# A change to a kernel

A Trainium2 kernel in raw Bass. Each change is traced through the code before it is run; then its result is given, and at the end why.

## The inputs

From the reference program:

~~~python
kernel_name = 'mk_sandwich_d2_jaxref_r8_be8f3e'
~~~

The reference program's inputs, by name, type and shape:

~~~text
L0_attn_x: float32 [4, 1024, 128]
L0_attn_Wqkv: float32 [384, 128]
L0_attn_Wout: float32 [128, 128]
L0_ffn_w_ln1: float32 [128]
L0_ffn_Wq: float32 [128, 1024]
L0_ffn_Wkva: float32 [128, 48]
L0_ffn_Wkvb: float32 [16, 512]
L0_ffn_Wo: float32 [1024, 128]
L0_ffn_w_ln2: float32 [128]
L0_ffn_Wgate: float32 [128, 8]
L0_ffn_expert_bias: float32 [8]
L0_ffn_Wg: float32 [8, 128, 64]
L0_ffn_Wu: float32 [8, 128, 64]
L0_ffn_Wd: float32 [8, 64, 128]
L0_ffn_sWg: float32 [1, 128, 64]
L0_ffn_sWu: float32 [1, 128, 64]
L0_ffn_sWd: float32 [1, 64, 128]
L1_attn_w_qkv: float32 [128, 384]
L1_ffn_U1: float32 [128, 32]
L1_ffn_V1: float32 [32, 512]
L1_ffn_b1: float32 [512]
L1_ffn_U2: float32 [512, 32]
L1_ffn_V2: float32 [32, 128]
L1_ffn_b2: float32 [128]
~~~

## The kernel

This version passes the check below. Parts that the changes do not touch are left out, as marked.

~~~python
from contextlib import ExitStack
import concourse.bass as bass
from concourse import mybir
import numpy as np
P = 128
F32 = mybir.dt.float32
BF16 = mybir.dt.bfloat16
ALU = mybir.AluOpType
ACT = mybir.ActivationFunctionType
AX_X = mybir.AxisListType.X
BATCH, T, C = 4, 1024, 128
TOK = BATCH * T
TILES = TOK // P
CH = 512
CT = CH // P
# ... lines 16 to 19 left out
ITEMS = BATCH * NQ
# ... lines 21 to 25 left out
BASE = 1
# ... lines 27 to 30 left out
EXPERTS, TOPK, INNER = 8, 2, 64
PAIRS = EXPERTS // 2
# ... lines 33 to 66 left out
def build(nc, ins, consts, out):
    stack = ExitStack()
    with stack:
# ... lines 70 to 82 left out
        def wait_alone(eng, semaphore, value, *others):
            pairs = [(x, v + BASE if isinstance(v, int) else eng.to_reg(v + BASE))
                     for x, v in ((semaphore, value), *others)]
            eng.wait_ge(semaphore, BASE + 1)
            for x, v in pairs:
                eng.wait_ge(x, v)
# ... lines 89 to 92 left out
        km_d = scratch("km_d", [BATCH, 3, MD, T], BF16)
# ... lines 94 to 108 left out
        ps = stack.enter_context(nc.psum_tensor("ps", [P, 8, UNIT], F32))
# ... lines 110 to 116 left out
        kterm_d = [scratch(f"kterm{c}_d", [BATCH, 2 * MD, T], BF16) for c in range(3)]
# ... lines 118 to 145 left out
        with nc.Block() as block:
# ... lines 147 to 166 left out
            def _(pe):
# ... lines 168 to 173 left out
                for half in range(2):
                    for h in range(8):
                        hh = 8 * half + h
                        mm = nc.tensor.matmul(ps[:, 1 + half, 0:C], w_sb["wkvb_z"][:, hh, :],
# ... lines 178 to 180 left out
            def _(dve):
                dve.wait_ge(fold_mm, 1 + BASE)
                for half in range(2):
                    for qd in range(2):
                        nc.vector.tensor_copy(
                            wabs[:, half, qd, :, :],
                            ps[:, 0, (half * 8 + qd * 4) * LAT:(half * 8 + qd * 4 + 4) * LAT]
# ... lines 188 to 191 left out
        def tiles_of(res, b, u):
            return res[:, bass.ds((b * HALVES + u) * CT, CT), :]
        class Norm:
# ... lines 195 to 219 left out
            def apply(self, dve, b, u, src, dst):
                dve.wait_ge(self.s_rstd, 2 * b + u + 1 + BASE)
                for t in range(CT):
                    i = nc.vector.tensor_scalar(dst[:, t, :], src[:, t, :], self.mv[:, u, t, 0:1],
                                                self.rstd[:, u, t:t + 1], ALU.subtract, ALU.mult)
                i.then_inc(self.s_out, 1)
        class RootMean:
# ... lines 227 to 236 left out
            def squares(self, act, b, u, src):
                used = act.to_reg(2 * b + BASE)
                act.wait_ge(self.s_go, 1 + BASE)
                act.wait_ge(self.s_ve, used)
                for t in range(CT):
                    i = nc.scalar.activation(self.junk[:, u, t, :], src[:, t, :], ACT.Square, scale=float(C) ** -0.5,
                                             accum_out=self.ms[:, u, t:t + 1])
                i.then_inc(self.s_ms, 1)
# ... lines 245 to 250 left out
            def apply(self, act, b, u, src, dst, dst_free):
                wait_alone(act, self.s_rinv, 2 * b + u + 1, dst_free)
                for t in range(CT):
                    i = nc.scalar.activation(dst[:, t, :], src[:, t, :], ACT.Copy, scale=self.rinv[:, u, t:t + 1])
                i.then_inc(self.s_out, 1)
# ... lines 256 to 259 left out
        def run_chunks(eng, body, front=(), rest=None):
            for step in front:
                step(0, 0)
            with eng.Fori(0, BATCH - 1) as b:
                body(b, 0, (b, 1))
                body(b, 1, (b + 1, 0))
                if rest is not None:
                    rest(b)
            body(BATCH - 1, 0, (BATCH - 1, 1))
            body(BATCH - 1, 1, None)
            if rest is not None:
                rest(BATCH - 1)
        def project_heads8(name, wq, wk, wv):
# ... lines 273 to 280 left out
            s_T = sem(name + "_T")
# ... lines 282 to 290 left out
            with nc.Block() as block:
                @block.vector
                def _(dve):
# ... lines 294 to 296 left out
                    with dve.Fori(0, BATCH) as b:
                        for u in range(2):
                            norm.stats(dve, b, u, tiles_of(x_res, b, u))
                        for u in range(2):
                            dve.wait_ge(s_T, 2 * b + BASE)
                            norm.apply(dve, b, u, tiles_of(x_res, b, u), xn[:, u, :, :])
# ... lines 303 to 314 left out
                def _(pool):
                    with pool.Fori(0, BATCH) as b:
# ... lines 317 to 324 left out
                def _(pe):
                    with pe.Fori(0, BATCH) as b:
                        for u in range(2):
                            pe.wait_ge(norm.s_out, 2 * b + u + 1 + BASE)
                            pe.wait_ge(s_xT, 2 * b + BASE)
                            transpose_chunk(u, xn[:, u, :, :]).then_inc(s_T, 1)
# ... lines 331 to 342 left out
                def _(act):
                    with act.Fori(0, BATCH) as b:
                        for u in range(2):
                            act.wait_ge(s_T, 2 * b + u + 1 + BASE)
# ... lines 347 to 359 left out
                def _(sp):
                    sp.wait_ge(s_pad, 2 + BASE)
                    with sp.Fori(0, BATCH) as b:
# ... lines 363 to 374 left out
                    for u in range(2):
                        sp.wait_ge(s_st[u], 16 * 7 * BATCH + BASE)
        def attention(name, scale, latent, has_max, clip):
# ... lines 378 to 411 left out
            def clear(eng, slots, done):
                for s in slots:
                    eng.memset(q_buf[:, s, 0:6 * T].bitcast(F32), 0.0).then_inc(done, 1)
# ... lines 415 to 418 left out
            def m_events(n, t, last):
                k = t + LEAD
                off, k = 1 + k // UNITS, k % UNITS
                if last is not None and last + off >= ITEMS:
# ... lines 423 to 428 left out
            def run_items(eng, item, first=None, rest=None):
                if first is not None:
                    first()
                item(0, 0, 0)
                with eng.Fori(0, BATCH - 1) as b:
                    for i in range(1, NQ + 1):
                        item(b, i, None)
                for i in range(1, NQ):
                    item(BATCH - 1, i, (BATCH - 1) * NQ + i)
                if rest is not None:
                    rest()
            def count_of(eng, b, i):
                if isinstance(b, int):
                    return b * NQ + i
                count = eng.alloc_register()
                eng.reg_mov(count, b * NQ + i)
                return eng.snap(count, donate=True, min_val=i, max_val=(BATCH - 2) * NQ + i)
            with nc.Block() as block:
                @block.sync
                def _(sp):
                    def load(b, i, off):
# ... lines 450 to 466 left out
                        else:
                            seq = b + (i + off) // NQ
                            quad = (i + off) % NQ
                            for pr in range(2):
                                for t in range(6):
                                    sp.dma_start(qs[64 * pr + 8 * t:64 * pr + 8 * t + 8, s, 0, pr:QUAD:2, :],
                                                 q8_d[bass.ds(n, 1), pr, QTERM[t], :, :, :]
                                                 .rearrange("n d h t -> (n d) h t")).then_inc(s_ld[s], 16)
                                for t0, cnt in ((0, 3), (3, 2), (5, 1)):
                                    sp.dma_start(
                                        qs[64 * pr + 8 * t0:64 * pr + 8 * (t0 + cnt), s, 1, 0:2, :],
                                        k8_d[bass.ds(n, 1), pr, 0:cnt, :, :, :]
                                        .rearrange("n c d h t -> (n c d) h t")).then_inc(s_ld[s], 16)
                            if has_max:
                                for pr in range(2):
                                    sp.dma_start(qs[64 * pr + 48:64 * pr + 51, s, 0, pr:QUAD:2, :],
                                                 qs[51:54, s, 0, pr:QUAD:2, :])\
# ... lines 484 to 487 left out
                    def maxima(b, i, off):
# ... lines 489 to 500 left out
                        else:
                            for pr in range(2):
                                sp.dma_start(qs[64 * pr + 48:64 * pr + 51, s, 0, pr:QUAD:2, :],
                                             mx_d[bass.ds(n, 1), :, :, :]
                                             .rearrange("n c (a r) t -> (n c) a r t", r=2)[:, :, pr, :])\
                                    .then_inc(s_mrow[s], 16)
                    def take_off_rows(half):
                        for s in (2 * half, 2 * half + 1):
                            for pr in range(2):
                                sp.dma_start(qs[64 * pr + 48:64 * pr + 51, s, 1, 0:2, :],
                                             minus_one.rearrange("p (a t) -> p a t", a=2))\
                                    .then_inc(s_oneld[half], 16)
# ... lines 513 to 526 left out
                    def item(b, i, last):
                        n = b * NQ + i
                        if last is None or last + 2 < ITEMS:
# ... lines 530 to 533 left out
                        if has_max and (last is None or last + 1 < ITEMS):
# ... lines 535 to 667 left out
                def _(dve):
# ... lines 669 to 722 left out
                    def item(b, i, last):
                        n = count_of(dve, b, i)
                        for t in range(UNITS):
# ... lines 726 to 731 left out
                            if has_max:
                                for off, k in m_events(None, t, last):
                                    reduce_unit(n, i, off, k)
                                if t == UNITS - LEAD + 1 and (last is None or last + 1 < ITEMS):
# ... lines 736 to 739 left out
        def finish_heads8(name, wo):
# ... lines 741 to 748 left out
            s_T = sem(name + "_T")
# ... lines 750 to 757 left out
            with nc.Block() as block:
                @block.sync
                def _(sp):
                    def load(b, u, ahead):
                        sp.wait_ge(s_T, 8 * b + 4 * u + 1 + BASE)
# ... lines 763 to 767 left out
                def _(pe):
                    pe.sem_inc(s_T, CT + 1)
                    if wo is not None:
                        pe.sem_inc(s_T2, 2)
                    def turn_outputs(b, u):
                        pe.wait_ge(s_ld[u], 16 * (b + 1) + BASE)
                        for t in range(CT):
# ... lines 775 to 778 left out
                            i.then_inc(s_T, 1)
                    def body(b, u, ahead):
                        if wo is not None:
                            pe.wait_ge(s_on, 8 * b + 4 * u + 4 + CT + BASE)
                            pe.wait_ge(s_c2, 2 * b + BASE)
                            transpose_chunk(2 + u, on[:, u, :, :]).then_inc(s_T2, 1)
                        if ahead is not None:
                            turn_outputs(*ahead)
                        if wo is not None:
                            pe.wait_ge(s_c2, 2 * b + u + 1 + BASE)
                            pe.wait_ge(s_yc, 2 * b + BASE)
                            for t in range(CT):
                                i = nc.tensor.matmul(ps[:, 4 + u, t * P:(t + 1) * P],
                                                     onT[:, u, t * P:(t + 1) * P], wo, start=True, stop=True)
                            i.then_inc(s_y, 1)
                    run_chunks(pe, body, (turn_outputs,))
                @block.scalar
                def _(act):
                    def body(b, u, ahead):
                        act.wait_ge(s_T2, 2 * b + u + 3 + BASE)
                        act.wait_ge(s_y, 2 * b + BASE)
                        nc.scalar.activation(onT[:, u, :], ps[:, 2 + u, :], ACT.Copy).then_inc(s_c2, 1)
                        act.wait_ge(s_y, 2 * b + u + 1 + BASE)
                        act.wait_ge(s_res, 2 * b + u + 1 + BASE)
                        nc.scalar.activation(y[:, u, :, :].rearrange("p a b -> p (a b)"), ps[:, 4 + u, :],
                                             ACT.Copy).then_inc(s_yc, 1)
                    if wo is not None:
                        run_chunks(act, body)
# ... lines 807 to 810 left out
                def _(dve):
                    dve.sem_inc(s_on, CT)
                    dve.sem_inc(s_res, 2)
                    def normalise(b, u):
                        if wo is not None:
                            dve.wait_ge(s_T2, 2 * b + u + 1 + BASE)
                        for t in range(CT):
                            dve.wait_ge(s_T, 8 * b + 4 * u + t + 2 + CT + BASE)
# ... lines 819 to 827 left out
                    def statistics(b, u):
                        if wo is not None:
# ... lines 830 to 832 left out
                        norm.stats(dve, b, u, (y if wo is not None else on)[:, u, :, :])
                    def body(b, u, ahead):
                        if wo is None:
                            statistics(b, u)
                        if u == 1 and wo is None:
                            add(b, 0)
                        if ahead is not None:
                            normalise(*ahead)
                        if u == 1 and wo is not None:
                            add(b, 0)
                        if wo is not None:
                            statistics(b, u)
                    def add(b, u):
                        src = (y if wo is not None else on)[:, u, :, :]
                        norm.apply(dve, b, u, src, src)
                        dve.wait_ge(norm.s_out, 2 * b + u + 1 + BASE)
                        nc.vector.tensor_tensor(tiles_of(x_res, b, u), tiles_of(x_res, b, u), src, ALU.add)\
                            .then_inc(s_res, 1)
                    run_chunks(dve, body, (normalise,), lambda b: add(b, 1))
        def project_latent():
# ... lines 853 to 855 left out
            rms = RootMean(name + "rm")
            xr = work(2, CT, C)
# ... lines 858 to 870 left out
            s_T = sem(name + "_T")
# ... lines 872 to 891 left out
            def step_ahead(j, ahead, at):
                if ahead is not None and j in at:
                    at[j](*ahead)
            with nc.Block() as block:
                @block.vector
                def _(dve):
# ... lines 898 to 902 left out
                    def statistics(b, u):
                        norm.stats(dve, b, u, tiles_of(x_res, b, u))
                    def apply(b, u):
                        dve.wait_ge(rms.s_out, 2 * b + BASE)
                        dve.wait_ge(s_xst[u], 16 * b + BASE)
                        norm.apply(dve, b, u, tiles_of(x_res, b, u), xx[:, u, :, :])
# ... lines 909 to 913 left out
                    def jobs(b, u, ahead):
# ... lines 915 to 919 left out
                        for j in range(JOBS):
# ... lines 921 to 934 left out
                            if old is not None:
                                third_part(b, *old)
                            step_ahead(j, ahead, {0: statistics, 1: apply})
# ... lines 938 to 940 left out
                    run_chunks(dve, jobs, (statistics, apply), drain)
                @block.gpsimd
                def _(pool):
                    pool.sem_inc(rms.s_go, 1)
# ... lines 945 to 952 left out
                    def jobs(b, u, ahead):
                        for j in range(JOBS):
# ... lines 955 to 964 left out
                            if old is not None:
                                first_rest(b, *old)
                            step_ahead(j, ahead, {0: lambda b, u: norm.inverse(pool, b, u),
                                                  2: lambda b, u: rms.inverse(pool, b, u)})
                    run_chunks(pool, jobs, (lambda b, u: norm.inverse(pool, b, u),
                                            lambda b, u: rms.inverse(pool, b, u)),
                               lambda b: first_rest(b, 1, JOBS - 1))
                @block.tensor
                def _(pe):
                    pe.sem_inc(s_mm, JOBS)
                    def turn(b, u):
                        pe.wait_ge(rms.s_out, 2 * b + u + 1 + BASE)
                        pe.wait_ge(s_xT, 2 * b + BASE)
                        transpose_chunk(u, xr[:, u, :, :]).then_inc(s_T, 1)
# ... lines 979 to 1003 left out
                def _(act):
                    def squares(b, u):
                        act.wait_ge(norm.s_out, 2 * b + u + 1 + BASE)
                        rms.squares(act, b, u, xx[:, u, :, :])
                    def apply(b, u):
                        rms.apply(act, b, u, xx[:, u, :, :], xr[:, u, :, :], (s_T, 2 * b))
                    def copy_turned(b, u):
                        act.wait_ge(s_T, 2 * b + u + 1 + BASE)
# ... lines 1012 to 1019 left out
                    def jobs(b, u, ahead):
                        for j in range(JOBS):
# ... lines 1022 to 1027 left out
                            if old is not None:
                                second_part(b, *old)
                            step_ahead(j, ahead, {1: squares, 3: apply, 5: copy_turned})
                    run_chunks(act, jobs, (squares, apply, copy_turned), lambda b: second_part(b, 1, JOBS - 1))
                @block.sync
                def _(sp):
# ... lines 1034 to 1066 left out
                    for u in range(2):
                        sp.wait_ge(s_vst[u], 16 * BATCH + BASE)
                        sp.wait_ge(s_xst[u], 16 * BATCH + BASE)
                    for j in range(JOBS):
                        sp.wait_ge(s_st[j], 16 * stores(j) * 2 * BATCH + BASE)
        x2_res = v_buf[:, :, :].rearrange("p a b -> p (a b)").rearrange("p (t c) -> p t c", c=C)
        def finish_latent():
# ... lines 1074 to 1082 left out
            s_T = sem(name + "_T")
# ... lines 1084 to 1089 left out
            with nc.Block() as block:
                @block.sync
                def _(sp):
                    def load(b, u, ahead):
                        sp.wait_ge(s_T, 8 * b + 4 * u + 1 + BASE)
# ... lines 1095 to 1103 left out
                def _(pe):
                    pe.sem_inc(s_T, CT + 1)
                    pe.sem_inc(s_T2, 3)
                    def turn_outputs(b, u):
                        pe.wait_ge(s_ld[u], 16 * (b + 1) + BASE)
                        for t in range(CT):
# ... lines 1110 to 1113 left out
                            i.then_inc(s_T, 1)
                    def body(b, u, ahead):
                        pe.wait_ge(s_on, 8 * b + 4 * u + 4 + 2 + BASE)
                        pe.wait_ge(s_c2, 4 * b + BASE)
                        for half in range(2):
                            for t in range(CT):
                                i = nc.tensor.transpose(ps[:, 2 + 2 * u + half, t * P:(t + 1) * P],
                                                        on[:, u, t, half * P:(half + 1) * P], identity[:, :])
                            i.then_inc(s_T2, 1)
                        if ahead is not None:
                            turn_outputs(*ahead)
                        pe.wait_ge(s_c2, 4 * b + 2 * u + 2 + BASE)
                        pe.wait_ge(s_x2, 2 * b + u + 1 + BASE)
                        for t in range(CT):
                            for half in range(2):
                                i = nc.tensor.matmul(ps[:, 6 + u, t * P:(t + 1) * P],
                                                     onT[:, u, half, t * P:(t + 1) * P], wout_m[:, half, :],
                                                     start=(half == 0), stop=(half == 1))
                        i.then_inc(s_y, 1)
                    run_chunks(pe, body, (turn_outputs,))
                @block.scalar
                def _(act):
                    def body(b, u, ahead):
                        for half in range(2):
                            act.wait_ge(s_T2, 4 * b + 2 * u + half + 4 + BASE)
                            act.wait_ge(s_y, 2 * b + BASE)
                            nc.scalar.activation(onT[:, u, half, :], ps[:, 2 + 2 * u + half, :], ACT.Copy)\
                                .then_inc(s_c2, 1)
                    run_chunks(act, body)
                @block.vector
                def _(dve):
                    dve.sem_inc(s_on, 2)
                    dve.sem_inc(s_x2, 2)
                    def normalise(b, u):
                        dve.wait_ge(s_T2, 4 * b + 2 * u + 1 + BASE)
                        for t in range(CT):
                            dve.wait_ge(s_T, 8 * b + 4 * u + t + 2 + CT + BASE)
                            o3 = ps[:, t % 2, :].rearrange("p (h w) -> p h w", w=VW)
                            nc.vector.reciprocal(rden[:, u, t, :], o3[:, :, LAT]).then_inc(s_rd, 1)
                            dve.wait_ge(s_rd, 8 * b + 4 * u + t + 1 + BASE)
                            nc.vector.tensor_tensor(
                                on[:, u, t, :].rearrange("p (h d) -> p h d", d=LAT), o3[:, :, 0:LAT],
                                rden[:, u, t, :].unsqueeze(2).to_broadcast([P, HEADS, LAT]), ALU.mult)\
                                .then_inc(s_on, 1)
                    def body(b, u, ahead):
                        if ahead is not None:
                            normalise(*ahead)
                        dve.wait_ge(s_y, 2 * b + u + 1 + BASE)
                        dve.wait_ge(s_xx[u], 16 * (b + 1) + BASE)
                        nc.vector.tensor_tensor(
                            tiles_of(x2_res, b, u), ps[:, 6 + u, :].rearrange("p (t c) -> p t c", c=C),
                            xx[:, u, :, :], ALU.add).then_inc(s_x2, 1)
                    run_chunks(dve, body, (normalise,))
        def experts():
            name = "me"
            area_at[0] = 0
            norm = Norm(name + "ln")
            rms = RootMean(name + "rm")
            GP = PAIRS + 1
            xr = work(2, CT, C)
            xrT = work(2, CH)
            prob = work(2, CT, EXPERTS)
            red = work(2, CT)
            cmp1 = work(2, CT, EXPERTS, EXPERTS)
            cmp2 = work(2, CT, EXPERTS, EXPERTS)
            rank = work(2, CT, EXPERTS)
            comb = work(2, CT, EXPERTS)
            combT = work(2, CH)
            silu = work(2, CH)
            hT = work(2, GP, CH)
            ffn = work(2, CT, C)
            s_T = sem(name + "_T")
            s_xT = sem(name + "_xT")
            s_lg = sem(name + "_lg")
            s_g = sem(name + "_g")
            s_gs = sem(name + "_gs")
            s_ex = sem(name + "_ex")
            s_cT = sem(name + "_cT")
            s_cc = sem(name + "_cc")
            s_gu = sem(name + "_gu")
            s_cb = sem(name + "_cb")
            s_si = sem(name + "_si")
            s_h = sem(name + "_h")
            s_hc = sem(name + "_hc")
            s_z = sem(name + "_z")
# ... lines 1199 to 1212 stand in the diff
                            nc.scalar.activation(xrT[:, u, :], ps[:, 0, :], ACT.Copy, scale=w_sb["ln2"][:, 0:1])\
                                .then_inc(s_xT, 1)
                        for u in range(2):
                            act.wait_ge(s_g, GATE * (2 * b + u) + 3 + BASE)
                            nc.scalar.activation(prob[:, u, :, :], prob[:, u, :, :], ACT.Exp).then_inc(s_ex, 1)
                        for u in range(2):
# ... lines 1219 to 1224 stand in the diff
                                rows = P if j < PAIRS else INNER
                                act.wait_ge(s_gu, n + 1 + BASE)
# ... lines 1227 to 1262 stand in the diff
                                n = 2 * GP * b + GP * u + j
                                rows = P if j < PAIRS else INNER
                                r = (GP * u + j) % 2
                                pe.wait_ge(s_h, n + 1 + BASE)
                                nc.tensor.matmul(ps[0:rows, 2 + r, :], w_sb["wg"][:, j * P:j * P + rows],
                                                 xrT[:, u, :], start=True, stop=True)
                                nc.tensor.matmul(ps[0:rows, 4 + r, :], w_sb["wu"][:, j * P:j * P + rows],
                                                 xrT[:, u, :], start=True, stop=True).then_inc(s_gu, 1)
                                if j < PAIRS:
# ... lines 1272 to 1280 stand in the diff
                                    i = nc.tensor.matmul(ps[:, 6 + u, t * P:(t + 1) * P],
# ... lines 1282 to 1287 stand in the diff
                    def gate(b, u):
                        c = [GATE * (2 * b + u)]
                        def step(i):
                            i.then_inc(s_g, 1)
                            c[0] = c[0] + 1
                            dve.wait_ge(s_g, c[0] + BASE)
# ... lines 1294 to 1302 stand in the diff
                            .then_inc(s_g, 1)
                        c[0] = c[0] + 1
                        dve.wait_ge(s_ex, 2 * b + u + 1 + BASE)
                        step(nc.vector.tensor_reduce(red[:, u, :], pr, AX_X, ALU.add))
                        step(nc.vector.reciprocal(red[:, u, :], red[:, u, :]))
                        step(nc.vector.tensor_tensor(pr, pr, red[:, u, :].unsqueeze(2).to_broadcast(shape), ALU.mult))
                        other = pr.unsqueeze(2).to_broadcast(big)
                        own = pr.unsqueeze(3).to_broadcast(big)
                        nc.vector.tensor_tensor(cmp1[:, u, :, :, :], other, own, ALU.is_gt)
                        step(nc.vector.tensor_tensor(cmp2[:, u, :, :, :], other, own, ALU.is_equal))
                        step(nc.vector.tensor_tensor(
                            cmp2[:, u, :, :, :], cmp2[:, u, :, :, :],
                            w_sb["earlier"][:, :].rearrange("p (a b) -> p a b", a=EXPERTS)
                            .unsqueeze(1).to_broadcast(big), ALU.mult))
                        step(nc.vector.tensor_tensor(cmp1[:, u, :, :, :], cmp1[:, u, :, :, :], cmp2[:, u, :, :, :],
                                                     ALU.add))
                        step(nc.vector.tensor_reduce(rank[:, u, :, :], cmp1[:, u, :, :, :], AX_X, ALU.add))
                        step(nc.vector.scalar_tensor_tensor(out=comb[:, u, :, :], in0=rank[:, u, :, :],
                                                            scalar=TOPK - 0.5, in1=pr, op0=ALU.is_lt, op1=ALU.mult))
                        nc.vector.tensor_reduce(red[:, u, :], comb[:, u, :, :], AX_X, ALU.add).then_inc(s_gs, 1)
                        dve.wait_ge(s_gs, 2 * (2 * b + u) + 1 + BASE)
                        nc.vector.reciprocal(red[:, u, :], red[:, u, :]).then_inc(s_gs, 1)
                        dve.wait_ge(s_gs, 2 * (2 * b + u) + 2 + BASE)
# ... lines 1326 to 1335 stand in the diff
                                n = 2 * GP * b + GP * u + j
                                rows = P if j < PAIRS else INNER
                                r = (GP * u + j) % 2
                                dve.wait_ge(s_si, n + 1 + BASE)
                                nc.vector.tensor_tensor(hT[0:rows, u, j, :], ps[0:rows, 4 + r, :],
                                                        silu[0:rows, r, :], ALU.mult).then_inc(s_h, 1)
                                if j < PAIRS:
                                    dve.wait_ge(s_h, n + 1 + 2 + BASE)
# ... lines 1344 to 1349 stand in the diff
                            nc.vector.tensor_tensor(ffn[:, u, :, :],
                                                    ps[:, 6 + u, :].rearrange("p (t c) -> p t c", c=C),
                                                    tiles_of(x2_res, b, u), ALU.add).then_inc(s_ff, 1)
                            dve.wait_ge(s_ff, 2 * b + u + 1 + BASE)
                            norm.stats(dve, b, u, ffn[:, u, :, :])
                        for u in range(2):
                            norm.apply(dve, b, u, ffn[:, u, :, :], ffn[:, u, :, :])
# ... lines 1357 to 1362 stand in the diff
            norm = Norm(name + "a")
            norm2 = Norm(name + "b")
            FB = DFF // P
            w1 = work(DFF)
            w2 = work(FB, C)
            xn = work(2, CT, C)
            xnT = work(2, CH)
            hT = work(2, FB, CH)
            y = work(2, CT, C)
            h_bank0, y_bank0 = 2, 6
            s_T = sem(name + "_T")
            s_xT = sem(name + "_xT")
            s_h = sem(name + "_h")
            s_gl = sem(name + "_gl")
            s_y = sem(name + "_y")
            s_yb = sem(name + "_yb")
            s_res = sem(name + "_res")
            s_st = [sem(f"{name}_st{u}") for u in range(2)]
            s_fold = sem(name + "_fold")
            s_w = sem(name + "_w")
            with nc.Block() as block:
                @block.vector
                def _(dve):
                    dve.sem_inc(s_yb, 2)
                    dve.wait_ge(s_fold, 1 + BASE)
                    nc.vector.tensor_copy(w1, ps[:, h_bank0, :])
                    nc.vector.tensor_copy(w2.rearrange("p f c -> p (f c)"), ps[:, h_bank0 + 1, :]).then_inc(s_w, 1)
                    def front(b, u):
                        norm.stats(dve, b, u, tiles_of(x_res, b, u))
                        dve.wait_ge(s_T, 2 * b + BASE)
                        norm.apply(dve, b, u, tiles_of(x_res, b, u), xn[:, u, :, :])
                    def body(b, u, ahead):
                        if not isinstance(b, int):
                            front(b + 1, u)
                        dve.wait_ge(s_y, 2 * b + u + 3 + BASE)
                        dve.wait_ge(s_res, 2 * b + BASE)
                        nc.vector.tensor_tensor(y[:, u, :, :],
                                                ps[:, y_bank0 + u, :].rearrange("p (t c) -> p t c", c=C),
                                                w_sb["b2"][:, :].unsqueeze(1).to_broadcast([P, CT, C]), ALU.add)\
                            .then_inc(s_yb, 1)
                        dve.wait_ge(s_yb, 2 * b + u + 3 + BASE)
                        norm2.stats(dve, b, u, y[:, u, :, :])
                        norm2.apply(dve, b, u, y[:, u, :, :], y[:, u, :, :])
                        dve.wait_ge(norm2.s_out, 2 * b + u + 1 + BASE)
                        nc.vector.tensor_tensor(tiles_of(x_res, b, u), tiles_of(x_res, b, u), y[:, u, :, :],
                                                ALU.add).then_inc(s_res, 1)
                    run_chunks(dve, body, (front, lambda b, u: front(0, 1)))
                @block.gpsimd
                def _(pool):
                    def body(b, u, ahead):
                        if not isinstance(b, int):
                            norm.inverse(pool, b + 1, u)
                        norm2.inverse(pool, b, u)
                    run_chunks(pool, body, (lambda b, u: norm.inverse(pool, 0, 0),
                                            lambda b, u: norm.inverse(pool, 0, 1)))
                @block.tensor
                def _(pe):
                    pe.sem_inc(s_h, FB + 1)
                    pe.sem_inc(s_y, 2)
                    nc.tensor.matmul(ps[:, h_bank0, :], w_sb["u1t"][:, :], w_sb["v1"][:, :], start=True, stop=True)
                    for f in range(FB):
                        i = nc.tensor.matmul(ps[:, h_bank0 + 1, f * C:(f + 1) * C], w_sb["u2t"][:, f * P:(f + 1) * P],
                                             w_sb["v2"][:, :], start=True, stop=True)
                    i.then_inc(s_fold, 1)
                    def turn(b, u):
                        pe.wait_ge(norm.s_out, 2 * b + u + 1 + BASE)
                        pe.wait_ge(s_xT, 2 * b + BASE)
                        transpose_chunk(u, xn[:, u, :, :]).then_inc(s_T, 1)
                    def body(b, u, ahead):
                        pe.wait_ge(s_xT, 2 * b + u + 1 + BASE)
                        for f in range(FB):
                            pe.wait_ge(s_gl, FB * (2 * b + u) + f + 1 + BASE)
                            nc.tensor.matmul(ps[:, h_bank0 + f, :], w1[:, f * P:(f + 1) * P], xnT[:, u, :],
                                             start=True, stop=True).then_inc(s_h, 1)
                        if ahead is not None:
                            turn(*ahead)
                        pe.wait_ge(s_yb, 2 * b + u + 1 + BASE)
                        pe.wait_ge(s_gl, FB * (2 * b + u + 2) + BASE)
                        for t in range(CT):
                            for f in range(FB):
                                i = nc.tensor.matmul(ps[:, y_bank0 + u, t * P:(t + 1) * P],
                                                     hT[:, u, f, t * P:(t + 1) * P], w2[:, f, :],
                                                     start=(f == 0), stop=(f == FB - 1))
                        i.then_inc(s_y, 1)
                    pe.wait_ge(s_w, 1 + BASE)
                    run_chunks(pe, body, (turn,))
                @block.scalar
                def _(act):
                    act.sem_inc(s_gl, FB)
                    def copy_turned(b, u):
                        act.wait_ge(s_T, 2 * b + u + 1 + BASE)
                        act.wait_ge(s_h, FB * (2 * b + u) + 1 + BASE)
                        nc.scalar.activation(xnT[:, u, :], ps[:, u, :], ACT.Copy).then_inc(s_xT, 1)
                    def body(b, u, ahead):
                        act.wait_ge(s_y, 2 * b + u + 1 + BASE)
                        for f in range(FB):
                            act.wait_ge(s_h, FB * (2 * b + u + 1) + f + 2 + BASE)
                            nc.scalar.activation(hT[:, u, f, :], ps[:, h_bank0 + f, :], ACT.Gelu_apprx_tanh,
                                                 bias=w_sb["b1"][:, f:f + 1]).then_inc(s_gl, 1)
                        if ahead is not None:
                            copy_turned(*ahead)
                    run_chunks(act, body, (copy_turned,))
                @block.sync
                def _(sp):
                    def body(b, u, ahead):
                        sp.wait_ge(s_res, 2 * b + u + 1 + BASE)
                        sp.dma_start(out.rearrange("b (t p) c -> p (b t) c", p=P)
                                     [:, bass.ds((b * HALVES + u) * CT, CT), :],
                                     tiles_of(x_res, b, u)).then_inc(s_st[u], 16)
                    run_chunks(sp, body)
                    for u in range(2):
                        sp.wait_ge(s_st[u], 16 * BATCH + BASE)
# ... lines 1475 to 1497 left out
def lay_out(inputs):
# ... lines 1499 to 1524 left out
    c["bias"] = np.broadcast_to(a["L0_ffn_expert_bias"], (P, EXPERTS))
# ... lines 1526 to 1529 left out
    c["wd"] = wd.reshape(PAIRS + 1, P, C).transpose(1, 0, 2)
# ... lines 1531 to 1539 left out
    e = np.arange(EXPERTS)
    c["earlier"] = np.broadcast_to((e[None, :] < e[:, None]).astype(f).reshape(-1), (P, EXPERTS * EXPERTS))
    c["spread"] = np.repeat(np.eye(EXPERTS, dtype=f), INNER, axis=1)
    return {k: np.ascontiguousarray(v) for k, v in c.items()}
def kernel(**inputs):
# ... lines 1545 to 1553 left out
    out = nc.dram_tensor("out", (BATCH, T, C), F32, kind="ExternalOutput").ap()
    build(nc, {"x": x}, consts, out)
    return run(nc, [arrays], core_ids=[0]).results[0]["out"]
~~~

## The check

Each version is built for the chip and then run in the instruction-level simulator with its race detector on. The run must end, and the outputs must be finite and agree with the reference within bounds. A version can fail by a data race, a semaphore race, a deadlock, NaN or inf, wrong values, a read of memory that it has not written, or a refusal by the build. The simulator fills memory that was never written with NaN and refuses most reads of bytes that still belong to an earlier tile.

## Change 1, to the kernel above

~~~diff
--- before.py
+++ after.py
@@ -1199,14 +1199,19 @@
             s_ff = sem(name + "_ff")
             s_res = sem(name + "_res")
             GATE = 12
+            def run_sequences(eng, body, front):
+                front(0)
+                with eng.Fori(0, BATCH - 1) as b:
+                    body(b, b + 1)
+                body(BATCH - 1, None)
             with nc.Block() as block:
                 @block.scalar
                 def _(act):
-                    with act.Fori(0, BATCH) as b:
-                        for u in range(2):
-                            rms.squares(act, b, u, tiles_of(x2_res, b, u))
-                        for u in range(2):
-                            rms.apply(act, b, u, tiles_of(x2_res, b, u), xr[:, u, :, :], (s_T, 2 * b))
+                    def squares(b, u):
+                        rms.squares(act, b, u, tiles_of(x2_res, b, u))
+                    def apply(b, u):
+                        rms.apply(act, b, u, tiles_of(x2_res, b, u), xr[:, u, :, :], (s_T, 2 * b))
+                    def rest_of_front(b):
                         for u in range(2):
                             act.wait_ge(s_T, 2 * b + u + 1 + BASE)
                             act.wait_ge(s_gu, 2 * GP * b + BASE)
@@ -1219,6 +1224,13 @@
                             act.wait_ge(s_cT, 2 * b + u + 1 + BASE)
                             nc.scalar.activation(combT[0:EXPERTS, u, :], ps[0:EXPERTS, 1, :], ACT.Copy)\
                                 .then_inc(s_cc, 1)
+                    def front(b):
+                        for step in (squares, apply):
+                            for u in range(2):
+                                step(b, u)
+                        rest_of_front(b)
+                    def body(b, following):
+                        steps = {1: (squares, 0), 2: (squares, 1), GP: (apply, 0), GP + 2: (apply, 1)}
                         for u in range(2):
                             for j in range(GP):
                                 n = 2 * GP * b + GP * u + j
@@ -1227,36 +1239,52 @@
                                 act.wait_ge(s_h, n + 1 + BASE)
                                 nc.scalar.activation(silu[0:rows, (GP * u + j) % 2, :],
                                                      ps[0:rows, 2 + (GP * u + j) % 2, :], ACT.Silu).then_inc(s_si, 1)
+                                if following is not None and GP * u + j in steps:
+                                    step, half = steps[GP * u + j]
+                                    step(following, half)
+                        if following is not None:
+                            rest_of_front(following)
+                    run_sequences(act, body, front)
                 @block.gpsimd
                 def _(pool):
                     pool.sem_inc(rms.s_go, 1)
-                    with pool.Fori(0, BATCH) as b:
+                    def front(b):
                         for u in range(2):
                             rms.inverse(pool, b, u)
+                    def body(b, following):
+                        if following is not None:
+                            front(following)
                         for u in range(2):
                             norm.inverse(pool, b, u)
+                    run_sequences(pool, body, front)
                 @block.tensor
                 def _(pe):
-                    with pe.Fori(0, BATCH) as b:
+                    def logits(b):
+                        pe.wait_ge(s_hc, 2 * PAIRS * b + BASE)
                         for u in range(2):
                             pe.wait_ge(rms.s_out, 2 * b + u + 1 + BASE)
                             pe.wait_ge(s_xT, 2 * b + u + BASE)
                             transpose_chunk(0, xr[:, u, :, :]).then_inc(s_T, 1)
                         for u in range(2):
                             pe.wait_ge(s_xT, 2 * b + u + 1 + BASE)
-                            pe.wait_ge(s_ff, 2 * b + BASE)
+                            pe.wait_ge(s_cc, 2 * b + BASE)
                             for t in range(CT):
-                                i = nc.tensor.matmul(ps[:, 6 + u, t * EXPERTS:(t + 1) * EXPERTS],
+                                i = nc.tensor.matmul(ps[:, 1, (u * CT + t) * EXPERTS:(u * CT + t + 1) * EXPERTS],
                                                      xrT[:, u, t * P:(t + 1) * P], w_sb["wgate"][:, :],
                                                      start=True, stop=True)
                             i.then_inc(s_lg, 1)
-                        for u in range(2):
-                            pe.wait_ge(s_g, GATE * (2 * b + u + 1) + BASE)
+                    def turn_gates(b):
+                        pe.wait_ge(s_g, GATE * (2 * b + 2) + BASE)
+                        for u in range(2):
                             pe.wait_ge(s_cc, 2 * b + u + BASE)
                             for t in range(CT):
                                 i = nc.tensor.transpose(ps[0:EXPERTS, 1, t * P:(t + 1) * P], comb[:, u, t, :],
                                                         identity[:, :])
                             i.then_inc(s_cT, 1)
+                    def front(b):
+                        logits(b)
+                        turn_gates(b)
+                    def body(b, following):
                         for u in range(2):
                             pe.wait_ge(s_cc, 2 * b + u + 1 + BASE)
                             for j in range(GP):
@@ -1272,9 +1300,12 @@
                                     pe.wait_ge(s_hc, PAIRS * (2 * b + u) + j + BASE)
                                     nc.tensor.matmul(ps[:, 0, :], w_sb["spread"][:, j * P:(j + 1) * P],
                                                      combT[0:EXPERTS, u, :], start=True, stop=True).then_inc(s_cb, 1)
+                        if following is not None:
+                            logits(following)
                         for u in range(2):
                             pe.wait_ge(s_hc, PAIRS * (2 * b + u + 1) + BASE)
                             pe.wait_ge(s_h, GP * (2 * b + u + 1) + 2 + BASE)
+                            pe.wait_ge(s_ff, 2 * b + BASE)
                             for t in range(CT):
                                 for j in range(GP):
                                     rows = P if j < PAIRS else INNER
@@ -1282,6 +1313,9 @@
                                                          hT[0:rows, u, j, t * P:(t + 1) * P],
                                                          w_sb["wd"][0:rows, j, :], start=(j == 0), stop=(j == GP - 1))
                             i.then_inc(s_z, 1)
+                        if following is not None:
+                            turn_gates(following)
+                    run_sequences(pe, body, front)
                 @block.vector
                 def _(dve):
                     dve.sem_inc(s_h, 2)
@@ -1294,9 +1328,9 @@
                         pr = prob[:, u, :, :]
                         shape = [P, CT, EXPERTS]
                         big = [P, CT, EXPERTS, EXPERTS]
-                        dve.wait_ge(s_lg, 2 * b + u + 1 + BASE)
+                        dve.wait_ge(s_lg, 2 * b + 2 + BASE)
                         step(nc.vector.tensor_tensor(
-                            pr, ps[:, 6 + u, 0:CT * EXPERTS].rearrange("p (t e) -> p t e", t=CT),
+                            pr, ps[:, 1, u * CT * EXPERTS:(u + 1) * CT * EXPERTS].rearrange("p (t e) -> p t e", t=CT),
                             w_sb["bias"][:, :].unsqueeze(1).to_broadcast(shape), ALU.add))
                         step(nc.vector.tensor_reduce(red[:, u, :], pr, AX_X, ALU.max))
                         nc.vector.tensor_tensor(pr, pr, red[:, u, :].unsqueeze(2).to_broadcast(shape), ALU.subtract)\
@@ -1326,10 +1360,11 @@
                         nc.vector.tensor_tensor(comb[:, u, :, :], comb[:, u, :, :],
                                                 red[:, u, :].unsqueeze(2).to_broadcast(shape), ALU.mult)\
                             .then_inc(s_g, 1)
-                    with dve.Fori(0, BATCH) as b:
+                    def front(b):
                         for u in range(2):
                             dve.wait_ge(s_cT, 2 * b + BASE)
                             gate(b, u)
+                    def body(b, following):
                         for u in range(2):
                             dve.wait_ge(s_z, 2 * b + BASE)
                             for j in range(GP):
@@ -1344,6 +1379,8 @@
                                     dve.wait_ge(s_cb, PAIRS * (2 * b + u) + j + 1 + BASE)
                                     nc.vector.tensor_tensor(hT[:, u, j, :], ps[:, 0, :], hT[:, u, j, :], ALU.mult)\
                                         .then_inc(s_hc, 1)
+                        if following is not None:
+                            front(following)
                         for u in range(2):
                             dve.wait_ge(s_z, 2 * b + u + 1 + BASE)
                             dve.wait_ge(s_res, 2 * b + BASE)
@@ -1357,6 +1394,7 @@
                             dve.wait_ge(norm.s_out, 2 * b + u + 1 + BASE)
                             nc.vector.tensor_tensor(tiles_of(x_res, b, u), tiles_of(x_res, b, u), ffn[:, u, :, :],
                                                     ALU.add).then_inc(s_res, 1)
+                    run_sequences(dve, body, front)
         def low_rank_ffn():
             name = "lf"
             area_at[0] = 0
~~~

### Trace

1. The diff, in order.
 - `run_sequences`: front(0), then body(b, b + 1) for b = 0..2, then body(3, None).
 - ACT: squares, apply and `rest_of_front` of the next sequence move into body. They touch junk, ms, xr, xrT, prob, combT and banks 0 and 1.
 - Pool: `rms.inverse` of b+1 comes before `norm.inverse` of b.
 - PE: split into `logits`, the expert loop, the down matmuls and `turn_gates`. Logits move from banks 6/7 to bank 1, columns 0..63. The s_ff wait moves to the down matmuls, and s_hc and s_cc waits are added.
 - DVE: gate waits for s_lg at 2b+2 and reads bank 1. `front(following)` sits between the hT work and ffn.

2. Constants: GP=5, PAIRS=4, GATE=12, BATCH=4. All counts below omit BASE. Sequence 0 fronts run outside the loop with integer b. `squares` uses `act.to_reg(2*b+BASE)` and `wait_alone` handles integers and expressions; `project_latent` calls both forms. Every front runs once for 0, 1, 2, 3 and every body once for 0, 1, 2, 3, so the totals of all semaphores are unchanged.

3. Bank 0. Can `transpose_chunk(0, ...)` for b+1 overwrite a spread product that DVE still reads? `pe.wait_ge(s_hc, 2 * PAIRS * b + BASE)` with b=1 needs 8, which is all eight products of sequence 0. The u=1 transpose needs s_xT at 2b+1, so ACT has copied u=0 out. The first spread matmul of sequence b comes after PE has passed s_xT 2b+2 in `logits`, so both ACT reads are over. Closed for b=0, 1 and 3 alike.

4. Bank 1, logits against the older combT copies. Logits of sequence 1 wait for `s_cc, 2 * b`, which is 2: both combT copies of sequence 0 have finished. The two halves use columns 0..31 and 32..63, in agreement with DVE's `u * CT * EXPERTS:(u + 1) * CT * EXPERTS`. Each matmul is start=True, stop=True over its own 8 columns. The Trainium skill (PSUM) says first_mm clears bits and leaves data, so the half-0 logits survive the half-1 matmuls.

5. Bank 1, collision between engines. Could DVE read half 0 while PE writes half 1? The skill's PSUM page makes disjoint columns of one bank × quadrant collide too. `dve.wait_ge(s_lg, 2 * b + 2 + BASE)` holds the first gate until both halves are written. The gate transposes write rows 0..7 of the same bank; `pe.wait_ge(s_g, GATE * (2 * b + 2) + BASE)` puts them after both gates, 24 counts for b=0 and 96 for b=3. The u=1 transpose waits for s_cc 2b+1, after ACT's read of u=0. No pair is left free.

6. Banks 6 and 7 hold only down products now. DVE's ffn of b-1 reads them and increments s_ff. The down matmuls of b wait for s_ff 2b: 0, 2, 4, 6. Two ffn increments per sequence meet that exactly. The removed wait in `logits` guarded these banks, and none of its accesses remain there.

7. xr and rms. ACT's apply(b+1, u) writes xr[:, u], which PE transposed for b. Its extra wait `(s_T, 2 * b)` with b=1 needs 2, both transposes of sequence 0. squares(b+1) overwrites ms; it waits for s_ve at 2(b+1), the same relation to its own index as before. On ACT, squares(b+1) still follows apply(b). The body of `RootMean.inverse` is left out; its per-sequence order relative to ACT is unchanged. The source, x2_res, is written by nobody in this block.

8. xrT. ACT overwrites xrT for b+1 in `rest_of_front`. It waits for `s_gu, 2 * GP * b`, which for sequence 1 is 10: every gate/up pair of sequence 0. Logits of sequence 0 are earlier on PE, and the skill states that matmuls complete in program order. Closed.

9. combT and comb. combT of b+1 is written after s_cT of b+1; PE's transposes there follow all spread matmuls of b, and their completion follows in order. comb[:, u] is rewritten by gate(b+1) only after `dve.wait_ge(s_cT, 2 * b)`, 2 for sequence 1, so both old transposes have read it. prob and red: gate(b) is finished on DVE with its step waits before gate(b+1), and Exp sits between s_g +3 and s_ex as before.

10. Expert loop. PE's s_h n+1 includes DVE's starting 2, so product n-2 has released banks 2+r and 4+r. ACT uses the same wait before silu[r]. The inserted steps at indices 1, 2, 5 and 7 touch neither. hT of b+1 starts after s_z 2(b+1), and `front(following)` does not write hT.

11. Deadlock, steady body b. ACT at index 1 needs s_ve from rms.inverse(b), already done. At index 5 it needs rinv of (b+1, 0). Pool must first have left norm.inverse(b-1), which needs DVE's stats of b-1; those need s_z of b-1, and PE issues those down matmuls before turn_gates(b). DVE issues those stats before its body b. So pool arrives without needing anything later from ACT. Does PE circle? logits(b+1) needs apply(b+1) at index 7 and s_hc 8(b+1), both supplied by the expert loop, then ACT's xrT copies after its tenth silu. The tenth silu needs gate/up matmuls already issued and, by its s_h wait, DVE's product n-2, which the expert loop supplies too. s_cc 2(b+1) came from the previous front.

12. The tail of that body: DVE gate(b+1) needs s_lg, issued before down(b), and s_ex from ACT. ACT's two Exp instructions precede its s_cT waits. PE down(b) needs s_hc and s_h of b, both before DVE's front, and s_ff 2b from the prior body. turn_gates(b+1) then has both gates; ACT copies combT; PE body(b+1) proceeds. DVE's ffn(b) waits for s_z, whose matmuls do not wait for anything from that ffn. In the last body, following is None: PE goes straight to down(3), pool does norm.inverse(3) and DVE does ffn(3). No cycle.

13. Norm. norm.inverse(b) on pool follows rms.inverse(b+1), whose s_ms comes from ACT index 1 and 2, not from DVE's norm.apply(b). DVE may stall for rstd, but pool does not wait for it. Norm's buffers keep their own b order. `Norm.stats` internals are left out, but their sequence of calls is the same.

14. Operands: DVE reads one PSUM tensor plus SBUF bias; Exp, Copy and transposes keep their form. No SBUF buffer or semaphore is added. Register demand grows with expressions in both b and b+1; `project_latent` uses both, but the total for the longer DVE body cannot be formed. It remains the small build risk.

15. Weighing: no printed line shows an unordered access, a miscounted wait or a cycle. The riskiest new access is the logits in bank 1, shared with gate transposes. It is closed by `dve.wait_ge(s_lg, 2 * b + 2 + BASE)`, `pe.wait_ge(s_g, GATE * (2 * b + 2) + BASE)` and the s_cc wait. The forecast is a pass.

Verdict before the run: it passes the check (chance of passing: 88 in 100).

### Result

The version passed the check.

## Why change 1 passed

A near version failed with a data race:

~~~text
PsumBankConflict: PSUM bank conflict (core 0): DVE READ(ps) and the earlier PE WRITE(ps) both use PSUM bank 1, partitions 0-31, and nothing orders them: the earlier instruction is PE instruction #8160 and engine DVE is only synchronized with PE instructions through #8156.
Prior Instruction I-17143 :  PE Matmult out=[dt.float32@ps_set+568:[[4096, 128], [1, 8]]] in=[dt.float32@w_wgate_set:[[8, 128], [1, 8]], dt.float32@q_buf_set+3048:[[24576, 128], [1, 128]]] start_tensor_calc=True stop_tensor_calc=True tile_size=(128, 128) tile_position=(0, 0)  update:S[me_lg]++1
[cut]
~~~

From that version to this one:

~~~diff
--- before.py
+++ after.py
@@ -1329,5 +1329,5 @@
                         shape = [P, CT, EXPERTS]
                         big = [P, CT, EXPERTS, EXPERTS]
-                        dve.wait_ge(s_lg, 2 * b + u + 1 + BASE)
+                        dve.wait_ge(s_lg, 2 * b + 2 + BASE)
                         step(nc.vector.tensor_tensor(
                             pr, ps[:, 1, u * CT * EXPERTS:(u + 1) * CT * EXPERTS].rearrange("p (t e) -> p t e", t=CT),
~~~

The easiest place to break is bank 1. `logits` writes both halves' results there, and `gate` reads them half by half. The read for half 0 uses columns 0 to 31 while PE can still be writing columns 32 to 63: different bytes, same bank and partitions. `dve.wait_ge(s_lg, 2 * b + 2 + BASE)` keeps it right, because both halves' last matmuls must finish before either gate reads.

The near version waited for `2 * b + u + 1 + BASE`, which for u=0 asks only for half 0. Its message names PE Matmult I-17143, with output at `ps_set+568`. With 512 fp32 per bank that is bank 1, column 56, so u=1, t=3: the last logits matmul, the one that updates `me_lg`. The DVE read is likely the bias add of half 0. DVE was synchronized only through #8156, four short of #8160, which fits the four matmuls of half 1.

The deciding rule stands in the message and in the Trainium skill's PSUM page: two engines may not use one bank in the same quadrant together, even at disjoint columns. The old code put the halves in banks 6 and 7, so a wait per half was enough there. Later gate transposes are held by `pe.wait_ge(s_g, GATE * (2 * b + 2) + BASE)`, and later logits by the added `s_cc` wait.

The trace in hindsight. The forecast was right. Step 5 decided it: it asked about DVE reading half 0 during PE's write of half 1 and closed it with the very line that differs from the near version. The counts hold: `s_g` 24 and 96, `s_hc` 8, `s_gu` 10, `s_ff` 0, 2, 4, 6, insertion indices 1, 2, 5 and 7. Steps 7, 11 and 13 lean on left-out lines of `RootMean` and `Norm`. The result settles their order and deadlock doubts for the simulated run, and the register doubt of step 14 for the build. A run on a chip is not run.

To carry over. When a change packs results that had separate PSUM banks into one bank, check that the reader's first wait covers every write to that bank and quadrant that is not itself held until after the read, not only the columns it reads.
